# Transformer block with context attention, self-attention and feed-forward layers

A Trainium2 kernel in raw Bass, and a series of changes to it. Each change is traced through the code, then its result is given.

The kernel runs a block of attention and feed-forward layers over two batches of 512 queries, with one hand-written instruction stream per engine. PE computes projections, scores, weighted sums and transposes into the PSUM banks ST, M, PV and DEN; ACT takes exponentials and copies sums out; DVE handles maxima and inverses; Pool sets constants and rearranges operands. The first attention has heads of width 8 and packs four heads into the four 32-partition quadrants, with the last 26 keys of each head in a unit of their own. Ring claims and counted semaphores order every reuse of a bank or buffer, and several views share the bytes of PT, V and R at different times. Matmuls called hold keep PE busy between dependent steps and write zeros into a bank that is free at that point.

## The inputs

The reference program's inputs, by name, type and shape:

~~~text
x: float32 [2, 512, 128]
ctx_768: float32 [2, 154, 96]
L0_xattn_Wq: float32 [128, 128]
L0_xattn_bq: float32 [128]
L0_xattn_Wk: float32 [96, 128]
L0_xattn_bk: float32 [128]
L0_xattn_Wv: float32 [96, 128]
L0_xattn_bv: float32 [128]
L0_xattn_Wo: float32 [128, 128]
L0_xattn_bo: float32 [128]
L0_xattn_ln_g: float32 [128]
L0_xattn_ln_b: float32 [128]
L0_xattn_W1: float32 [128, 512]
L0_xattn_b1: float32 [512]
L0_xattn_W2: float32 [512, 128]
L0_xattn_b2: float32 [128]
L1_xattn_Wq1: float32 [128, 1024]
L1_xattn_Wk1: float32 [128, 1024]
L1_xattn_Wv1: float32 [128, 1024]
L1_xattn_Wo1: float32 [1024, 128]
L1_xattn_bo1: float32 [128]
L1_xattn_Wq2: float32 [128, 1024]
L1_xattn_Wk2: float32 [96, 1024]
L1_xattn_Wv2: float32 [96, 1024]
L1_xattn_Wo2: float32 [1024, 128]
L1_xattn_bo2: float32 [128]
L1_xattn_Wp: float32 [128, 1024]
L1_xattn_bp: float32 [1024]
L1_xattn_Wf: float32 [512, 128]
L1_xattn_bf: float32 [128]
L1_xattn_g1: float32 [128]
L1_xattn_b1: float32 [128]
L1_xattn_g2: float32 [128]
L1_xattn_b2: float32 [128]
L1_xattn_g3: float32 [128]
L1_xattn_b3: float32 [128]
~~~

## The kernel

This version passes the check below. Parts that the changes do not touch are left out, as marked.

~~~python
import itertools
from contextlib import ExitStack
import concourse.bass as bass
from concourse import mybir
P = 128
D = 128
B = 2
N = 512
NT = B * N // P
TB = N // P
C = 96
S = 154
SC = S // 2
S1 = P
S2 = S - S1
H = 16
HD0 = D // H
HD = 64
INNER = H * HD
FF = 4 * D
EPS = 1e-5
NPAIR = B * H // 2
PAIRS = H // 2
NG = 2 * NPAIR
HN = N // 2
# ... lines 26 to 28 left out
ALU = mybir.AluOpType
ACT = mybir.ActivationFunctionType
AX = mybir.AxisListType.X
COL = dict(bq0=0, bk0=4, nq0=8, nk0=9, ln_g=10, ln_b=11, b1=12, g1=16, c1=17, g2=18, c2=19, g3=20, c3=21, bp=22, low=30, bv0=31)
NCOL = 32
ROW = dict(bo0=0, b20=1, bo1=2, bo2=3, bf=4)
def build(nc, a, out):
    ctx = ExitStack()
    with ctx:
        def sb(name, shape, dt=F32):
            return ctx.enter_context(nc.sbuf_tensor(name, shape, dt))
        def sem(name):
            return ctx.enter_context(nc.semaphore(name))
# ... lines 42 to 46 left out
        X = sb("X", [P, NT, D])
        O = sb("O", [P, NT, D])
        XC = sb("XC", [P, NT, D])
# ... lines 50 to 58 left out
        R = sb("R", [P, 3, 2, 2, N], F32R)
        PT = sb("PT", [P, 2, 8, N])
        V = sb("V", [P, NT, INNER])
        AT = sb("AT", [P, 8, B * N])
        psums = sb("psums", [P, 4, 2, N])
        maxw = sb("maxw", [P, 2, TB, P])
        mrows = sb("mrows", [P, 2, N], F32R)
        onesr = sb("onesr", [P, P], F32R)
        denw = sb("denw", [P, PAIRS // 2, 32])
        sel = sb("sel", [P, PAIRS, P], F32R)
        recw = sb("recw", [P, N], F32R)
        st6 = sb("st6", [P, TB, 6])
        mv = sb("mv", [P, TB, 2])
        rstd = sb("rstd", [P, TB, 1])
        work = sb("work", [P, 2, N])
        lnv = sb("lnv", [P, TB, 1])
        recs = work[:, 0, :]
        zeros = work[:, 0, 0:P]
        Rflat = R[:, :, :, :, :].rearrange("p a b c n -> p (a b c n)")
        Q0 = Rflat[:, 0:4 * B * N].rearrange("p (t n) -> p t n", t=4)
        K0 = Rflat[:, 4096:4096 + 4 * B * S].rearrange("p (t b k) -> p t b k", t=4, b=B)
        K0d = [v.rearrange("p (t k) -> p t k", t=4) for v in (Rflat[:, 5328:5328 + 4 * P], recw[:, :])]
        PT0 = PT[:, :, 0:5, :]
        selflat = psums[:, 0, :, :].rearrange("p h n -> p (h n)")
        wo0 = psums[:, 3, 1, 0:D]
        Vflat = V[:, :, :].rearrange("p t n -> p (t n)")
        V0all = Vflat[:, 0:1280]
        V0last = PT[:, 0, 5:7, :].rearrange("p c n -> p (c n)")
        V0cells = V0all.rearrange("p (k u w) -> p k u w", u=4, w=16)
        wq0 = Vflat[:, 1600:2112].rearrange("p (t n) -> p t n", t=4)
        wk0 = Vflat[0:C, 2112:2624].rearrange("p (t n) -> p t n", t=4)
        wv0 = Vflat[0:C, 2624:2752]
        maxw0 = maxw[:, :, :, :].rearrange("p b t (a g f) -> p b t a g f", a=2, g=2)
        PT1 = PT[:, :, :, :].rearrange("p a (c h) n -> p a c h n", h=2)
        def whole0(n, half):
            k = n % 3
            at = 2752 + 2664 * half + 2 * N * k
            return Vflat[:, at:at + (2 * N if k < 2 else 4 * S)]
        ST = [ctx.enter_context(nc.psum_tensor(f"ST{i}", [P, 2, N], F32)) for i in range(2)]
        PV = ctx.enter_context(nc.psum_tensor("PV", [P, N], F32))
        DEN = ctx.enter_context(nc.psum_tensor("DEN", [P, N], F32))
        M = [ctx.enter_context(nc.psum_tensor(f"M{i}", [P, N], F32)) for i in range(2)]
        ld = {k: sem(f"ld_{k}") for k in ("xT0", "xT1", "wq0", "wk0", "ctxT", "wv0", "cols", "rows", "x", "ident", "wo0", "sel",
                                          "w1", "w2", "wq1", "wk1", "wv1", "wo1", "wq2", "wk2", "wv2", "wo2", "wp", "wf")}
        q0_done = sem("q0_done")
        full_done = sem("full_done")
        half_done = sem("half_done")
        split_done = [sem("split0_done"), sem("split1_done")]
        k0d_zero = sem("k0d_zero")
        k0d_done = sem("k0d_done")
        full_v = sem("full_v")
        v0_done = sem("v0_done")
        v0_ready = sem("v0_ready")
        v0_zero = sem("v0_zero")
        v0_last = sem("v0_last")
        consts_set = sem("consts_set")
        maxw_zero = sem("maxw_zero")
        pad_zero = sem("pad_zero")
        warm_set = sem("warm_set")
        m_full = sem("m_full")
        m_free = sem("m_free")
        t_full = sem("t_full")
        mrow_set = sem("mrow_set")
        m0_full = sem("m0_full")
        m0_free = sem("m0_free")
        t0_full = sem("t0_full")
        less0 = sem("less0")
        st0_done = sem("st0_done")
        exp0_done = sem("exp0_done")
        pv0_done = sem("pv0_done")
        cp0_done = sem("cp0_done")
        tn0_full = sem("tn0_full")
        inv0_done = sem("inv0_done")
        mul0_done = sem("mul0_done")
        back0_full = sem("back0_full")
        norm0_done = sem("norm0_done")
# ... lines 135 to 152 left out
        def pair(g):
            ph = self_att if g < NPAIR else cross_att
            return ph, g - ph.first
        def maxima_units(g):
            return range(TB if g < NPAIR else 2)
        VALUES = {6: (0, TB), 7: (0, TB + 2), 9: (1, 0), 10: (1, 1), 12: (1, 2), 13: (1, 3)}
        SPREADS = {9: (None, 0), 10: (None, 1), 11: (2, 3), 18: (None, 0), 19: (1, 2), 20: (3, None),
# ... lines 160 to 189 left out
        ring, side, max_bank, turn0_bank = {}, {}, [], {}
        def bank(key):
            return ST[ring[key]]
        def half_bank(key):
            return M[side[key]][:, :] if key in side else ST[ring[key]][:, 0, :]
        def head(h):
            return slice(HD * h, HD * (h + 1))
        def split_parts(n):
            b, k = n // 3, n % 3
            if k < 2:
                return Q0[:, 2 * k:2 * k + 2, b * N:(b + 1) * N], 2 * N, COL["nq0"]
            return K0[:, :, b, 0:S], 4 * S, COL["nk0"]
        def proj0_bank(n, t):
            b, k = n // 3, n % 3
            if n < 2:
                return bank(("q0", n))[:, t % 2, :]
            pairs = (M[0], M[1]) if n in (2, 4) else (PV, DEN)
            return pairs[t % 2][:, :] if k < 2 else pairs[t // 2][:, (t % 2) * S:(t % 2 + 1) * S]
        half0_bank = (PV, DEN)
        scores0_bank = {}
        def scores0_count(n, u):
            return 5 * n + u + 1 if n < TB else 5 * TB + 3 * (n - TB) + u + 1
        def wide0(n):
            return n <= TB
        def second_bank(b):
            return DEN[:, :] if b == 0 else half_bank(("w2", b))
        def gated_bank(n):
            if n % 2 == 0:
                return M[0][:, :], M[1][:, :]
            if n == 3:
                return PV[:, :], DEN[:, :]
            return bank(("wp", n))[:, 0, :], bank(("wp", n))[:, 1, :]
        def rows_of(b, half=None):
            return (TB * b, TB) if half is None else (TB * b + TB // 2 * half, TB // 2)
        def queries_of(half):
            return slice(N + HN * half, N + HN * (half + 1))
        block = ctx.enter_context(nc.Block())
        @block.tensor
        def _(pe):
            s_uses, m_uses, m_count = [], [], [0]
            seen = set()
            def claim(key, freed, count):
                k = len(s_uses)
                if k >= 2:
                    pe.wait_ge(*s_uses[k - 2])
                s_uses.append((freed, count))
                ring[key] = k % 2
                return ST[k % 2]
# ... lines 238 to 247 left out
            def claim_half(key, freed, count, among_maxima):
                if not among_maxima:
                    return claim(key, freed, count)[:, 0, :]
                side[key] = len(m_uses) % 2
                return claim_m(freed, count)[:, :]
            def loaded(*keys):
                for key in keys:
                    if key not in seen:
                        seen.add(key)
                        pe.wait_ge(ld[key], 16)
            def hold(count, dst):
                for _ in range(count):
                    pe.matmul(dst[:, 0:N // 2], zeros, work[:, 1, 0:N // 2], start=True, stop=True)
# ... lines 261 to 281 left out
            def values0():
                loaded("wv0")
                pe.wait_ge(pad_zero, 1)
                u = claim("v0", v0_ready, 1)[:, 0, :]
                for b in range(B):
                    k = b * S
                    pe.matmul(u[:, b * D:(b + 1) * D], ctxT[:, k:k + S1], wv0, start=True, stop=True)
                    for g in range(4):
                        at, w = slice(2 * D + 32 * b, 2 * D + 32 * b + 32), slice(32 * g, 32 * g + 32)
                        ins = pe.matmul(u[w, at], ctxT[:, k + S1:k + S1 + 32], wv0[:, w], start=True, stop=True)
                ins.then_inc(v0_done, 1)
            def scores_max0(dst, n, qt, g):
                b, t = n // TB, n % TB
                q = slice(b * N + qt * P, b * N + (qt + 1) * P)
                return pe.matmul(dst[:, (qt % 2) * S:(qt % 2 + 1) * S], Q0[32 * g:32 * g + 24, t, q],
                                 K0[32 * g:32 * g + 24, t, b, 0:S], start=True, stop=True)
            def maxima0(n, *units):
                pe.wait_ge(split_done[n // TB], 3)
                if wide0(n):
                    for k in units:
                        u = claim(("m0", n, k), m0_free, TB * n + k + 1)
                        for v in range(2):
                            for a in range(2):
                                ins = scores_max0(u[:, a], n, 2 * (k // 2) + v, 2 * (k % 2) + a)
                        ins.then_inc(m0_full, 1)
                else:
                    for k in units[::2]:
                        m = claim_m(), claim_m()
                        for v in range(2):
                            for a in range(2):
                                ins = scores_max0(m[a], n, 2 * (k // 4) + v, k % 4 + a)
                                if v == 1:
                                    ins.then_inc(m_full, 1)
            def turn0(n):
                if wide0(n):
                    loaded("ident")
                    pe.wait_ge(m0_free, TB * (n + 1))
                    m = claim(("turn0", n), less0, n + 1)[:, 0, :]
                else:
                    pe.wait_ge(m_free, m_count[0])
                    turn0_bank[n] = len(m_uses) % 2
                    m = claim_m(less0, n + 1)
                for qt in range(TB):
                    ins = pe.transpose(m[:, qt * P:(qt + 1) * P], maxw[:, n % 2, qt, :], ident[:, :])
                ins.then_inc(t0_full, 1)
            def scores0(n, *units):
                b, t = n // TB, n % TB
                q = slice(b * N, (b + 1) * N)
                for u in units:
                    if u == 0:
                        pe.wait_ge(less0, n + 1)
                    done = scores0_count(n, u)
                    if b == 0:
                        scores0_bank[n, u] = len(m_uses) % 2
                        claim_m(exp0_done, done)
                        dst = (M[scores0_bank[n, u]][:, :],)
                        heads = (u,) if u < 4 else ()
                    else:
                        s = claim(("s0", n, u), exp0_done, done)
                        dst = (s[:, 0, :], s[:, 1, :])
                        heads = (2 * u, 2 * u + 1) if u < 2 else ()
                    for v, g in enumerate(heads):
                        r = slice(32 * g, 32 * g + 28)
                        ins = pe.matmul(dst[v], K0[r, t, b, 0:S1], Q0[r, t, q], start=True, stop=True)
                    if not heads:
                        pe.wait_ge(k0d_done, 4 * (b + 1))
                        ins = pe.matmul(dst[0], K0d[b][:, t, :], Q0[:, t, q], start=True, stop=True)
                    ins.then_inc(st0_done, 1)
            def weigh0(n, c):
                b, t = n // TB, n % TB
                units = 5 if b == 0 else 3
                pe.wait_ge(exp0_done, scores0_count(n, units - 2 + c))
                if n == 0 and c == 0:
                    pe.wait_ge(full_done, 6)
                if b == 1 and t % 2 == 0 and c == 0:
                    pe.wait_ge(cp0_done, t // 2 + 1)
                if n == 6 and c == 0:
                    pe.wait_ge(w2_read, 1)
                if c == 0:
                    for g in range(4):
                        at = b * 512 + g * P + 32 * t
                        pe.matmul(half0_bank[t // 2][32 * g:32 * g + 32, :], V0all[:, at:at + 32], PT0[:, n % 2, g, :],
                                  start=(t % 2 == 0), stop=False)
                else:
                    if n == 0:
                        pe.wait_ge(v0_last, 5)
                    at = (b * TB + t) * P
                    pe.matmul(half0_bank[t // 2][:, :], V0last[:, at:at + P], PT0[:, n % 2, 4, :],
                              start=False, stop=(t % 2 == 1)).then_inc(pv0_done, 1)
            def to_queries0(b, s):
                pe.wait_ge(cp0_done, 2 * b + s + 1)
                u = claim(("n0", b, s), mul0_done, 2 * b + s + 1)
                for qt in range(TB):
                    at = b * N + qt * P
                    ins = pe.transpose(u[:, 0, qt * P:(qt + 1) * P], AT[:, 5 + s, at:at + P], ident[:, :])
                ins.then_inc(tn0_full, 1)
            def back0(b):
                pe.wait_ge(mul0_done, 2 * b + 2)
                u = claim_half(("b0", b), norm0_done, b + 1, b == 1)
                for qt in range(TB):
                    at = b * N + qt * P
                    ins = pe.transpose(u[:, qt * P:(qt + 1) * P], AT[:, 7, at:at + P], ident[:, :])
                ins.then_inc(back0_full, 1)
            def out0(b):
                loaded("wo0")
                pe.wait_ge(norm0_done, b + 1)
                u = claim_half(("o", 0, b), o_read[0], b + 1, b == 1)
                for t in range(TB):
                    ins = pe.matmul(u[:, t * P:(t + 1) * P], AT[:, 4, (TB * b + t) * P:(TB * b + t + 1) * P], wo0,
                                    start=True, stop=True)
                ins.then_inc(o_done[0], 1)
            def turn(n, b, among_maxima=True):
                pe.wait_ge(xc_done[n], b + 1)
                u = claim_half(("t", n, b), xn_done[n], b + 1, among_maxima)
                for t in range(TB):
                    ins = pe.transpose(u[:, t * P:(t + 1) * P], XC[:, TB * b + t, :], ident[:, :])
                ins.then_inc(t_done[n], 1)
# ... lines 399 to 401 left out
                for n in (2 * b, 2 * b + 1):
                    u = claim(("w1", n), gelu_done, 2 * (n + 1))
                    for mm in range(2):
                        m = 2 * (n % 2) + mm
                        ins = pe.matmul(u[:, mm, :], w1[:, m * P:(m + 1) * P], xnT[:, b * N:(b + 1) * N], start=True, stop=True)
                    ins.then_inc(w1_done, 1)
                    if n == 0:
                        maxima0(6, 4, 5)
                    if n == 1:
                        maxima0(6, 6, 7)
                        weigh0(5, 1)
            def second(b):
                loaded("w2")
                pe.wait_ge(gelu_done, 4 * (b + 1))
                u = second_bank(b)[:, :] if b == 0 else claim_half(("w2", b), w2_read, b + 1, True)
                for t in range(TB):
                    for m in range(4):
                        ins = pe.matmul(u[:, t * P:(t + 1) * P], AT[:, m, (TB * b + t) * P:(TB * b + t + 1) * P], w2[:, m, :],
                                        start=(m == 0), stop=(m == 3))
                        if b == 0 and 4 * t + m in (7, 9, 11, 13):
                            k = 4 * t + m - 7
                            maxima0(7, k, k + 1)
                    if b == 0 and t == 0:
                        turn0(6)
                    if b == 0 and t == 1:
                        scores0(6, 0, 1)
                ins.then_inc(w2_done, 1)
            pe.wait_ge(warm_set, 1)
            hold(2, DEN)
            loaded("xT0", "wq0")
            queries0(0)
            queries0(1)
            loaded("ctxT", "wk0")
            keys0(2)
            loaded("xT1")
            queries0(3)
            values0()
            hold(2, bank("v0")[:, 1, :])
            maxima0(0, 0, 1)
            queries0(4, 0)
            maxima0(0, 2)
            queries0(4, 1)
            maxima0(0, 3)
            keys0(5)
            maxima0(1, 0)
            turn0(0)
            for n in range(TB):
                maxima0(n + 1, 1)
                if n > 0:
                    weigh0(n - 1, 0)
                else:
                    hold(HOLD0, bank(("turn0", 0))[:, 1, :])
                scores0(n, 0, 1)
                maxima0(n + 1, 2)
                if n > 0:
                    weigh0(n - 1, 1)
                else:
                    pe.wait_ge(full_done, 6)
                    hold(HOLD0, PV)
                scores0(n, 2, 3)
                maxima0(n + 1, 3)
                scores0(n, 4)
                if n < TB - 1:
                    maxima0(n + 2, 0)
                turn0(n + 1)
            to_queries0(0, 0)
            maxima0(5, 0, 1)
            weigh0(3, 0)
            maxima0(5, 2, 3)
            weigh0(3, 1)
            scores0(4, 0)
            maxima0(5, 4, 5)
            to_queries0(0, 1)
            back0(0)
            scores0(4, 1)
            maxima0(5, 6, 7)
            out0(0)
            scores0(4, 2)
            turn0(5)
            weigh0(4, 0)
            scores0(5, 0, 1)
            maxima0(6, 0, 1)
            weigh0(4, 1)
            turn(0, 0, False)
            maxima0(6, 2, 3)
            weigh0(5, 0)
            scores0(5, 2)
            hidden(0)
            second(0)
            turn0(7)
            scores0(6, 2)
            weigh0(6, 0)
            scores0(7, 0)
            weigh0(6, 1)
            scores0(7, 1)
            turn(1, 0, False)
            weigh0(7, 0)
            scores0(7, 2)
            def values(n, t, among_maxima=False):
                r, src, w = (P, xnT, Wv) if n == 0 else (SC, ctxT, Wv[0:C, :])
                if among_maxima:
                    u = [claim_half(("v", n, t, v), va_done[n], t + 1, True) for v in range(2)]
# ... lines 504 to 520 left out
            def head_max(g, c, h):
                ph, i = pair(g)
                if c == 0 and h == 0:
                    pe.wait_ge(ph.hi, i + 1)
                r = R[:, g % 3, 0]
                m = claim_m()
                for qt, at in ((c, 0),) if ph is self_att else ((2 * c, 0), (2 * c + 1, S)):
                    ins = pe.matmul(m[:, at:at + ph.NK], r[head(h), 0, qt * P:(qt + 1) * P], r[head(h), 1, 0:ph.NK],
                                    start=True, stop=True)
                ins.then_inc(m_full, 1)
            def scores_max(g, c):
                for h in range(2):
                    head_max(g, c, h)
            def turn_pair(g):
                pe.wait_ge(m_free, m_count[0])
                u = claim(("turn", g), mrow_set, g + 1)
                for qt in range(TB):
                    ins = pe.transpose(u[:, 0, qt * P:(qt + 1) * P], maxw[:, g % 2, qt, :], ident[:, :])
                ins.then_inc(t_full, 1)
            def scores(g, c, unit=None, at=0):
                ph, i = pair(g)
                u = claim(("st", g, c), ph.exp, ph.units * i + c + 1)
                k = slice(c * ph.KC, (c + 1) * ph.KC)
                for n in range(4):
                    beside = unit is not None and n == at
                    if beside:
                        head_max(g + 1, unit, 0)
                    if c == 0 and n == 0:
                        pe.wait_ge(ph.lo, i + 1)
                    if c == 0 and n == 3:
                        pe.wait_ge(mrow_set, g + 1)
                    for h in (1, 0) if beside else (0, 1):
                        if n < 3:
                            part_k, part_q = ((0, 0), (0, 1), (1, 0))[n]
                            ins = pe.matmul(u[0:ph.KC, h, :], R[head(h), g % 3, part_k, 1, k], R[head(h), g % 3, part_q, 0, :],
                                            start=(n == 0), stop=False)
                        else:
                            ins = pe.matmul(u[0:ph.KC, h, :], onesr[head(h), 0:ph.KC], mrows[head(h), g % 2, :],
                                            start=False, stop=True)
                    if beside:
                        head_max(g + 1, unit, 1)
                ins.then_inc(ph.st, 1)
            def weigh(g, c):
                ph, i = pair(g)
                b, j = i // PAIRS, i % PAIRS
                pe.wait_ge(ph.exp, i * ph.units + c + 1)
                if c == 0 and g in (0, PAIRS, NPAIR):
                    pe.wait_ge(va_done[g // NPAIR], 4 if g == NPAIR else TB * (b + 1))
                if c == 0 and g >= 1:
                    old, o = pair(g - 1)
                    pe.wait_ge(old.pvs, o + 1)
                for h in range(2):
                    ins = pe.matmul(PV[head(h), :], V[0:ph.KC, b * ph.NC + c, (2 * j + h) * HD:(2 * j + h + 1) * HD],
                                    PT1[0:ph.KC, g % 2, c, h, :], start=(c == 0), stop=(c == ph.NC - 1))
                if c == ph.NC - 1:
                    ins.then_inc(ph.pv, 1)
            def denominators(g):
# ... lines 578 to 581 left out
                pe.wait_ge(ph.sum, i + 1)
                if j == 1 and g >= PAIRS:
                    pe.wait_ge(rec_done, g // PAIRS)
                for q in range(4):
                    ins = pe.matmul(DEN[32 * q:32 * q + 32, :], denw[0:ph.KC, j // 2, :], psums[0:ph.KC, (g - 1 + q // 2) % 4, q % 2, :],
                                    start=(j == 1), stop=(j == PAIRS - 1))
                ins.then_inc(ph.den, 1)
            def last_denominators():
                g = NG - 1
                pe.wait_ge(cross_att.sum, NPAIR - 1)
                for q in range(2):
                    pe.matmul(DEN[32 * q:32 * q + 32, :], denw[0:SC, PAIRS // 2 - 1, :], psums[0:SC, (g - 1) % 4, q, :],
                              start=False, stop=True)
                for c in range(2):
                    for h in range(2):
                        ins = pe.matmul(DEN[64 + 32 * h:96 + 32 * h, :], denw[0:SC, PAIRS // 2 - 1, :], PT1[0:SC, g % 2, c, h, :],
                                        start=False, stop=(c == 1))
                ins.then_inc(cross_att.den, 1)
            def spread_inverse(k, m, among_maxima=False):
                pe.wait_ge(recw_done, k + 1)
                done = 4 * k + m + 1
# ... lines 603 to 651 left out
            def turn_last(half):
                pe.wait_ge(xc_done[3], half + 2)
                first, count = rows_of(1, half)
                for t in range(count):
                    ins = pe.transpose(M[half][:, t * P:(t + 1) * P], XC[:, first + t, :], ident[:, :])
                ins.then_inc(t_done[3], 1)
# ... lines 658 to 666 left out
            def last_product(dst, first, count):
                for t in range(count):
                    at = (first + t) * P
                    for m in range(4):
                        ins = pe.matmul(dst[:, t * P:(t + 1) * P], AT[:, m, at:at + P], wf[:, m, :], start=(m == 0), stop=(m == 3))
                ins.then_inc(wf_done, 1)
# ... lines 673 to 696 left out
            def side_before(g):
# ... lines 698 to 706 left out
                if g == 30:
                    turn(3, 0, False)
            def side_behind(g):
                if g == 0:
# ... lines 711 to 719 left out
                if g in (6, 7):
                    values(0, VALUES[g][1] + 1, True)
                if g in SPREADS and SPREADS[g][1] is not None:
                    spread_inverse(g // 8 - 1, SPREADS[g][1], True)
                if g in (12, 20):
# ... lines 725 to 729 left out
            def attention():
                start_attention()
                for g in range(NG - 1):
# ... lines 733 to 742 left out
                    if g == 21:
                        turn(2, 1, False)
                all_scores(NG - 1)
            attention()
# ... lines 747 to 759 left out
            pe.wait_ge(glu_done, 4)
            last_product(PV[:, :], *rows_of(0))
            turn_last(1)
            for half in range(2):
# ... lines 764 to 770 left out
            def load(key, dst, src):
                sp.dma_start(dst, src).then_inc(ld[key], 16)
# ... lines 773 to 807 left out
        def _(pool):
            steps = [0]
            def link(ins):
                steps[0] += 1
                ins.then_inc(pool_step, 1)
                pool.wait_ge(pool_step, steps[0])
            pool.memset(ctxT[:, B * S:B * S + 8], 0.0).then_inc(pad_zero, 1)
            pool.memset(maxw[:, :, :, :], 0.0).then_inc(maxw_zero, 1)
            link(pool.memset(V0all, 0.0))
            pool.memset(V0cells[:, :, ::3, HD0:HD0 + 1], 1.0).then_inc(v0_zero, 1)
            for b in range(B):
                pool.memset(K0d[b].bitcast(F32), 0.0).then_inc(k0d_zero, 1)
            link(pool.memset(onesr[:, :].bitcast(F32), 0.0))
            for h in range(2):
                link(pool.memset(onesr[HD * h:HD * h + 1, :].bitcast(F32), 1.0))
            link(pool.memset(denw[:, :, :], 0.0))
            link(pool.memset(denw[:, 0, :], 1.0))
            for j in range(1, PAIRS // 2):
                for k in (j, 16 + j):
                    link(pool.memset(denw[:, 0, k:k + 1], 0.0))
                    pool.memset(denw[:, j, k:k + 1], 1.0)
            pool.memset(V0last, 0.0).then_inc(v0_last, 1)
            pool.wait_ge(ld["sel"], 16)
            pool.tensor_copy(sel[:, :, :].rearrange("p j m -> p (j m)"), selflat).then_inc(consts_set, 1)
            pool.wait_ge(consts_set, 1)
            def diagonal0(b):
                pool.wait_ge(split_done[b], 3)
                for g in range(4):
                    r = slice(32 * g, 32 * g + 32)
                    pool.tensor_copy(K0d[b][r, :, 32 * g:32 * g + S2], K0[r, :, b, S1:S]).then_inc(k0d_done, 1)
                pool.wait_ge(k0d_done, 4 * (b + 1))
            def diagonal_values0():
                pool.wait_ge(v0_ready, 1)
                pool.wait_ge(v0_last, 1)
                pool.wait_ge(split_done[1], 2)
                cells = V0last.rearrange("p (k n) -> p k n", n=P)
                for g in range(4):
                    r = slice(32 * g, 32 * g + S2)
                    pool.tensor_copy(cells[r, :, 32 * g:32 * g + 32],
                                     V0all[r, 1024:1280].rearrange("p (n w) -> p n w", w=32)).then_inc(v0_last, 1)
                pool.wait_ge(v0_last, 5)
            pool.wait_ge(k0d_zero, B)
            diagonal0(0)
            for n in range(3, 6):
                if n == 5:
                    diagonal_values0()
                pool.wait_ge(half_done, n + 1)
                dst = split_parts(n)[0]
                w = S if n % 3 == 2 else N
                pool.tensor_tensor(dst, whole0(n, 1).rearrange("p (t k) -> p t k", k=w),
                                   whole0(n, 0).rearrange("p (t k) -> p t k", k=w), ALU.add).then_inc(split_done[1], 1)
            diagonal0(1)
            pool.wait_ge(ld["x"], 16)
            pool.wait_ge(ld["rows"], 16)
            for t in range(NT):
                ins = pool.tensor_tensor(X[:, t, :], X[:, t, :], rows[:, ROW["b20"], :], ALU.add)
            link(ins)
            def add_first(b):
                pool.wait_ge(o_read[0], b + 1)
                x = X[:, TB * b:TB * (b + 1), :]
                pool.tensor_tensor(x, x, O[:, TB * b:TB * (b + 1), :], ALU.add).then_inc(resid_done, 1)
            add_first(0)
            def add_bias(n, name, b, half=None):
                if n == 1:
                    pool.wait_ge(xc_done[1], b + 1)
                first, count = rows_of(b, half)
                for t in range(first, first + count):
# ... lines 875 to 927 left out
        def _(act):
            steps = [0]
            def link(ins):
                steps[0] += 1
                ins.then_inc(act_step, 1)
                act.wait_ge(act_step, steps[0])
# ... lines 934 to 936 left out
            def whole(n):
                act.wait_ge(q0_done, n + 1)
                if n >= 3:
                    act.wait_ge(split_done[0], n - 2)
                k = n % 3
                dst = whole0(n, 0)
                for t in (2 * k,) if n < 2 else (2 * k, 2 * k + 1) if k < 2 else range(4):
                    w, at, bias = (N, t % 2, COL["bq0"] + t) if k < 2 else (S, t, COL["bk0"] + t)
                    ins = act.activation(dst[:, at * w:(at + 1) * w], proj0_bank(n, t), ACT.Identity, bias=cols[:, bias:bias + 1])
                ins.then_inc(full_done, 1)
            def lead0(n):
# ... lines 948 to 959 left out
            def exponentials0(n, *units):
                for u in units:
                    act.wait_ge(st0_done, scores0_count(n, u))
                    if n >= 2 and u == 0:
                        act.wait_ge(pv0_done, n - 1)
                    if n < TB:
                        ins = act.activation(PT0[:, n % 2, u, :], M[scores0_bank[n, u]][:, :], ACT.Exp, scale=HD0 ** -0.5)
                    elif u < 2:
                        ins = act.activation(PT0[:, n % 2, 2 * u:2 * u + 2, :], bank(("s0", n, u))[:, :, :], ACT.Exp,
                                             scale=HD0 ** -0.5)
                    else:
                        ins = act.activation(PT0[:, n % 2, 4, :], bank(("s0", n, u))[:, 0, :], ACT.Exp, scale=HD0 ** -0.5)
                    ins.then_inc(exp0_done, 1)
            def values0():
                act.wait_ge(v0_done, 1)
                act.wait_ge(v0_zero, 1)
                u = bank("v0")[:, 0, :]
                for b in range(B):
                    act.activation(V0cells[:, 8 * b:8 * b + 8, ::3, 0:HD0],
                                   u[:, b * D:(b + 1) * D].rearrange("p (k t e) -> p k t e", t=2, e=HD0), ACT.Copy)
                    at = 2 * D + 32 * b
                    ins = act.activation(V0cells[:, 16 + 2 * b:18 + 2 * b, ::3, 0:HD0],
                                         u[:, at:at + 32].rearrange("p (k t e) -> p k t e", t=2, e=HD0), ACT.Copy)
                ins.then_inc(v0_ready, 1)
            def copy_half0(b, s):
                act.wait_ge(pv0_done, TB * b + 2 * s + 2)
                act.activation(AT[:, 5 + s, b * N:(b + 1) * N], half0_bank[s][:, :], ACT.Copy).then_inc(cp0_done, 1)
            def values_bias0(b):
                act.wait_ge(back0_full, b + 1)
                act.activation(AT[:, 4, b * N:(b + 1) * N], half_bank(("b0", b)), ACT.Identity,
                               bias=cols[:, COL["bv0"]:COL["bv0"] + 1]).then_inc(norm0_done, 1)
# ... lines 991 to 998 left out
            def root(n, b):
                act.wait_ge(var_done[n], b + 1)
                link(act.activation(lnv[:, :, :], mv[:, :, 1:2], ACT.Ln))
                act.activation(rstd[:, :, :], lnv[:, :, :], ACT.Exp, scale=-0.5).then_inc(rs_done[n], 1)
            def scale_features(n, b):
                g, c = ((COL["ln_g"], COL["ln_b"]), (COL["g1"], COL["c1"]), (COL["g2"], COL["c2"]), (COL["g3"], COL["c3"]))[n]
                turned = half_bank(("t", n, b))
                act.wait_ge(t_done[n], b + 1)
                act.activation(xnT[:, b * N:(b + 1) * N], turned, ACT.Identity,
                               scale=cols[:, g:g + 1], bias=cols[:, c:c + 1]).then_inc(xn_done[n], 1)
            def values(n, t, among_maxima=False):
                r = P if n == 0 else SC
                act.wait_ge(v_done[n], t + 1)
# ... lines 1012 to 1027 left out
            def maxima_rows(g):
                act.wait_ge(t_full, g + 1)
                act.activation(mrows[:, g % 2, :], bank(("turn", g))[:, 0, :], ACT.Copy).then_inc(mrow_set, 1)
            def exponentials(g, c):
                ph, i = pair(g)
# ... lines 1033 to 1039 left out
            def weighted(g):
                ph, i = pair(g)
                act.wait_ge(ph.pv, i + 1)
                b, j = i // PAIRS, i % PAIRS
                act.activation(AT[:, j, b * N:(b + 1) * N], PV[:, :], ACT.Copy).then_inc(ph.pvs, 1)
            def inverse_guess(k):
                act.wait_ge((self_att, cross_att)[k // B].den, PAIRS // 2 * (k % B + 1))
                if k >= 1:
                    act.wait_ge(recw_done, k)
                link(act.activation(work[:, 1, :], DEN[:, :], ACT.Ln))
                act.activation(work[:, 0, :], work[:, 1, :], ACT.Exp, scale=-1.0).then_inc(guess_done, 1)
# ... lines 1051 to 1096 left out
            def gate(n):
                act.wait_ge(wp_done, n + 1)
                act.activation(PT[:, 0, 4 + n, :], gated_bank(n)[0], ACT.Gelu,
                               bias=cols[:, COL["bp"] + 4 + n:COL["bp"] + 5 + n]).then_inc(gate_done, 1)
            def root_last(half):
                s = rows_of(0, half)[0]
                s = slice(s, s + TB // 2)
                act.wait_ge(var_done[3], half + 2)
                link(act.activation(lnv[:, s, :], mv[:, s, 1:2], ACT.Ln))
                act.activation(rstd[:, s, :], lnv[:, s, :], ACT.Exp, scale=-0.5).then_inc(rs_done[3], 1)
            def scale_last(half):
                act.wait_ge(t_done[3], half + 2)
                act.activation(xnT[:, queries_of(half)], M[half][:, 0:HN], ACT.Identity, scale=cols[:, COL["g3"]:COL["g3"] + 1],
                               bias=cols[:, COL["c3"]:COL["c3"] + 1]).then_inc(xn_done[3], 1)
            def gates_last(half, k):
                act.wait_ge(wp_done, TB + 2 * half + k + 1)
                for w in range(2):
                    m = 2 * k + w
                    act.activation(PT[:, 1, 4 + m, HN * half:HN * (half + 1)], bank(("wpl", half, k))[:, 0, HN * w:HN * (w + 1)],
                                   ACT.Gelu, bias=cols[:, COL["bp"] + 4 + m:COL["bp"] + 5 + m]).then_inc(gate_done, 1)
# ... lines 1117 to 1160 left out
        def _(dve):
            steps, ring = [0], [0]
            def link(ins):
                steps[0] += 1
                ins.then_inc(dve_step, 1)
                dve.wait_ge(dve_step, steps[0])
            def row(name):
                return rows[:, ROW[name], :]
            def take():
                k = ring[0]
                ring[0] += 1
                dve.wait_ge(m_full, k + 1)
                return M[max_bank[k]]
            dve.memset(work[:, :, :], 0.0).then_inc(warm_set, 1)
            dve.wait_ge(ld["cols"], 16)
            def full0(n):
                t = 2 * n + 1
                dve.wait_ge(q0_done, n + 1)
                dve.tensor_scalar(whole0(n, 0)[:, N:2 * N], proj0_bank(n, t), cols[:, COL["bq0"] + t:COL["bq0"] + t + 1], None,
                                  ALU.add).then_inc(full_v, 1)
            def split0(n):
                dve.wait_ge(half_done, n + 1)
                dst, w, mask = split_parts(n)
                k = S if n == 2 else N
                lead, full = (whole0(n, half).rearrange("p (t k) -> p t k", k=k) for half in (1, 0))
                dve.scalar_tensor_tensor(dst, lead, cols[:, mask:mask + 1], full, ALU.mult, ALU.add).then_inc(split_done[0], 1)
            full0(0)
            full0(1)
            for n in range(3):
                split0(n)
            def maxima0(n, *units):
                t = n % TB
                for k in units:
                    if wide0(n):
                        dve.wait_ge(m0_full, TB * n + k + 1)
                        q = 2 * (k // 2)
                        dve.tensor_reduce(maxw0[:, n % 2, q:q + 2, k % 2, :, 24 + t].rearrange("p v a -> p a v"),
                                          bank(("m0", n, k))[:, :, 0:2 * S].rearrange("p a (v k) -> p a v k", v=2), AX, ALU.max,
                                          negate=True).then_inc(m0_free, 1)
                    else:
                        q, g = 2 * (k // 4), k % 4
                        dve.tensor_reduce(maxw0[:, n % 2, q:q + 2, g // 2, g % 2, 24 + t],
                                          take()[:, 0:2 * S].rearrange("p (v k) -> p v k", v=2), AX, ALU.max,
                                          negate=True).then_inc(m_free, 1)
# ... lines 1205 to 1245 left out
            def tiles(u):
                return u.rearrange("p (t d) -> p t d", t=TB)
            def half(b):
                return slice(TB * b, TB * (b + 1))
# ... lines 1250 to 1308 left out
            def inverse(k):
                dve.wait_ge(guess_done, k + 1)
                dve.tensor_tensor(work[:, 1, :], DEN[:, :], work[:, 0, :], ALU.mult).then_inc(rec_done, 1)
                dve.wait_ge(rec_done, k + 1)
                link(dve.scalar_tensor_tensor(work[:, 0, :], work[:, 1, :], -2.0, work[:, 0, :], ALU.add, ALU.mult))
            def inverse_split(k):
                link(dve.tensor_copy(recw[:, :], recs[:, :]))
                dve.scalar_tensor_tensor(recw[:, :], recw[:, :].bitcast(F32), cols[:, COL["low"]:COL["low"] + 1], recs[:, :],
                                         ALU.mult, ALU.add).then_inc(recw_done, 1)
            def normalise(k, m, among_maxima=False):
                ph, b = (self_att, cross_att)[k // B], k % B
                dve.wait_ge(spread_done, 4 * k + m + 1)
# ... lines 1321 to 1368 left out
            def glu(n):
                dve.wait_ge(gate_done, n + 1)
                dve.scalar_tensor_tensor(AT[:, n, 0:N], gated_bank(n)[1], cols[:, COL["bp"] + n:COL["bp"] + n + 1], PT[:, 0, 4 + n, :],
                                         ALU.add, ALU.mult).then_inc(glu_done, 1)
# ... lines 1373 to 1378 left out
            def add_rows(x, dst, count, done):
                dve.tensor_tensor(x, dst.rearrange("p (t d) -> p t d", t=count), x, ALU.add).then_inc(done, 1)
# ... lines 1381 to 1394 left out
            def final(k, src, first, count):
                dve.wait_ge(wf_done, k + 1)
                dve.wait_ge(bias_done[3], k + 1)
                add_rows(X[:, first:first + count, :], src[:, 0:count * P], count, y_done)
# ... lines 1399 to 1417 left out
def kernel(**inputs):
# ... lines 1419 to 1421 left out
    def get(name):
        return np.ascontiguousarray(inputs[name])
# ... lines 1424 to 1465 left out
    for name, array in arrays.items():
        array = np.ascontiguousarray(array)
        feed[f"in_{name}"] = array
        args[name] = nc.dram_tensor(f"in_{name}", array.shape, mybir.dt.from_np(array.dtype), kind="ExternalInput").ap()
    out = nc.dram_tensor("out_y", (B, N, D), F32, kind="ExternalOutput").ap()
# ... lines 1471 to 1474 left out
~~~

## The check

Each version is built for the chip and then run in the instruction-level simulator with its race detector on. The run must end, and the outputs must be finite and agree with the reference within bounds. A version can fail by a data race (a PSUM bank conflict among them), a semaphore race, a deadlock, NaN or inf, wrong values, a read of memory that it has not written, or a refusal by the build. The simulator fills memory that was never written with NaN and refuses most reads of bytes that still belong to an earlier tile.

## Change 1, to the kernel above

This one passes the check and is taken as given; a later change starts from it.

~~~diff
--- before.py
+++ after.py
@@ -110,7 +110,6 @@
         v0_done = sem("v0_done")
         v0_ready = sem("v0_ready")
         v0_zero = sem("v0_zero")
-        v0_last = sem("v0_last")
         consts_set = sem("consts_set")
         maxw_zero = sem("maxw_zero")
         pad_zero = sem("pad_zero")
@@ -357,17 +356,16 @@
                     pe.wait_ge(cp0_done, t // 2 + 1)
                 if n == 6 and c == 0:
                     pe.wait_ge(w2_read, 1)
-                if c == 0:
-                    for g in range(4):
-                        at = b * 512 + g * P + 32 * t
-                        pe.matmul(half0_bank[t // 2][32 * g:32 * g + 32, :], V0all[:, at:at + 32], PT0[:, n % 2, g, :],
-                                  start=(t % 2 == 0), stop=False)
-                else:
-                    if n == 0:
-                        pe.wait_ge(v0_last, 5)
-                    at = (b * TB + t) * P
-                    pe.matmul(half0_bank[t // 2][:, :], V0last[:, at:at + P], PT0[:, n % 2, 4, :],
-                              start=False, stop=(t % 2 == 1)).then_inc(pv0_done, 1)
+                for g in range(4):
+                    if c == 0:
+                        r, at, p = slice(0, S1), b * 512 + g * P + 32 * t, PT0[:, n % 2, g, :]
+                    else:
+                        r, at = slice(32 * g, 32 * g + S2), 1024 + b * P + 32 * t
+                        p = PT0[r, n % 2, 4, :]
+                    ins = pe.matmul(half0_bank[t // 2][32 * g:32 * g + 32, :], V0all[r, at:at + 32], p,
+                                    start=(t % 2 == 0 and c == 0), stop=(t % 2 == 1 and c == 1))
+                if c == 1:
+                    ins.then_inc(pv0_done, 1)
             def to_queries0(b, s):
                 pe.wait_ge(cp0_done, 2 * b + s + 1)
                 u = claim(("n0", b, s), mul0_done, 2 * b + s + 1)
@@ -826,7 +824,6 @@
                 for k in (j, 16 + j):
                     link(pool.memset(denw[:, 0, k:k + 1], 0.0))
                     pool.memset(denw[:, j, k:k + 1], 1.0)
-            pool.memset(V0last, 0.0).then_inc(v0_last, 1)
             pool.wait_ge(ld["sel"], 16)
             pool.tensor_copy(sel[:, :, :].rearrange("p j m -> p (j m)"), selflat).then_inc(consts_set, 1)
             pool.wait_ge(consts_set, 1)
@@ -836,21 +833,9 @@
                     r = slice(32 * g, 32 * g + 32)
                     pool.tensor_copy(K0d[b][r, :, 32 * g:32 * g + S2], K0[r, :, b, S1:S]).then_inc(k0d_done, 1)
                 pool.wait_ge(k0d_done, 4 * (b + 1))
-            def diagonal_values0():
-                pool.wait_ge(v0_ready, 1)
-                pool.wait_ge(v0_last, 1)
-                pool.wait_ge(split_done[1], 2)
-                cells = V0last.rearrange("p (k n) -> p k n", n=P)
-                for g in range(4):
-                    r = slice(32 * g, 32 * g + S2)
-                    pool.tensor_copy(cells[r, :, 32 * g:32 * g + 32],
-                                     V0all[r, 1024:1280].rearrange("p (n w) -> p n w", w=32)).then_inc(v0_last, 1)
-                pool.wait_ge(v0_last, 5)
             pool.wait_ge(k0d_zero, B)
             diagonal0(0)
             for n in range(3, 6):
-                if n == 5:
-                    diagonal_values0()
                 pool.wait_ge(half_done, n + 1)
                 dst = split_parts(n)[0]
                 w = S if n % 3 == 2 else N
~~~

## Change 2, to the kernel above

This one passes the check and is taken as given; some later changes start from it.

~~~diff
--- before.py
+++ after.py
@@ -420,6 +420,9 @@
                                         start=(m == 0), stop=(m == 3))
                         if b == 0 and 4 * t + m in (7, 9, 11, 13):
                             k = 4 * t + m - 7
+                            if k == 0:
+                                pe.wait_ge(cp0_done, 3)
+                            hold(1, PV)
                             maxima0(7, k, k + 1)
                     if b == 0 and t == 0:
                         turn0(6)
@@ -446,6 +449,7 @@
             maxima0(1, 0)
             turn0(0)
             for n in range(TB):
+                hold(1, bank(("turn0", n))[:, 1, :])
                 maxima0(n + 1, 1)
                 if n > 0:
                     weigh0(n - 1, 0)
@@ -460,6 +464,9 @@
                     hold(HOLD0, PV)
                 scores0(n, 2, 3)
                 maxima0(n + 1, 3)
+                if n == 3:
+                    pe.wait_ge(cp0_done, 1)
+                hold(1, DEN if n < 3 else PV)
                 scores0(n, 4)
                 if n < TB - 1:
                     maxima0(n + 2, 0)
@@ -479,6 +486,7 @@
             scores0(4, 2)
             turn0(5)
             weigh0(4, 0)
+            hold(2, DEN)
             scores0(5, 0, 1)
             maxima0(6, 0, 1)
             weigh0(4, 1)
~~~

## Change 3, on top of change 2

This one passes the check and is taken as given; a later change starts from it.

~~~diff
--- before.py
+++ after.py
@@ -420,9 +420,6 @@
                                         start=(m == 0), stop=(m == 3))
                         if b == 0 and 4 * t + m in (7, 9, 11, 13):
                             k = 4 * t + m - 7
-                            if k == 0:
-                                pe.wait_ge(cp0_done, 3)
-                            hold(1, PV)
                             maxima0(7, k, k + 1)
                     if b == 0 and t == 0:
                         turn0(6)
@@ -449,7 +446,6 @@
             maxima0(1, 0)
             turn0(0)
             for n in range(TB):
-                hold(1, bank(("turn0", n))[:, 1, :])
                 maxima0(n + 1, 1)
                 if n > 0:
                     weigh0(n - 1, 0)
@@ -479,6 +475,7 @@
             scores0(4, 0)
             maxima0(5, 4, 5)
             to_queries0(0, 1)
+            hold(1, DEN)
             back0(0)
             scores0(4, 1)
             maxima0(5, 6, 7)
~~~

## Change 4, on top of change 1

~~~diff
--- before.py
+++ after.py
@@ -110,6 +110,7 @@
         v0_done = sem("v0_done")
         v0_ready = sem("v0_ready")
         v0_zero = sem("v0_zero")
+        v0_last = sem("v0_last")
         consts_set = sem("consts_set")
         maxw_zero = sem("maxw_zero")
         pad_zero = sem("pad_zero")
@@ -824,6 +825,7 @@
                 for k in (j, 16 + j):
                     link(pool.memset(denw[:, 0, k:k + 1], 0.0))
                     pool.memset(denw[:, j, k:k + 1], 1.0)
+            pool.memset(V0last, 0.0).then_inc(v0_last, 1)
             pool.wait_ge(ld["sel"], 16)
             pool.tensor_copy(sel[:, :, :].rearrange("p j m -> p (j m)"), selflat).then_inc(consts_set, 1)
             pool.wait_ge(consts_set, 1)
@@ -833,9 +835,21 @@
                     r = slice(32 * g, 32 * g + 32)
                     pool.tensor_copy(K0d[b][r, :, 32 * g:32 * g + S2], K0[r, :, b, S1:S]).then_inc(k0d_done, 1)
                 pool.wait_ge(k0d_done, 4 * (b + 1))
+            def diagonal_values0():
+                pool.wait_ge(v0_ready, 1)
+                pool.wait_ge(v0_last, 1)
+                pool.wait_ge(split_done[1], 2)
+                cells = V0last.rearrange("p (k n) -> p k n", n=P)
+                for g in range(4):
+                    r = slice(32 * g, 32 * g + S2)
+                    pool.tensor_copy(cells[r, :, 32 * g:32 * g + 32],
+                                     V0all[r, 1024:1280].rearrange("p (n w) -> p n w", w=32)).then_inc(v0_last, 1)
+                pool.wait_ge(v0_last, 5)
             pool.wait_ge(k0d_zero, B)
             diagonal0(0)
             for n in range(3, 6):
+                if n == 5:
+                    diagonal_values0()
                 pool.wait_ge(half_done, n + 1)
                 dst = split_parts(n)[0]
                 w = S if n % 3 == 2 else N
~~~

The change brings back the semaphore v0_last, the zeroing of V0last and diagonal_values0, while weigh0 keeps reading V0all directly. Two things are to be checked: whether Pool's writes to V0last are ordered before later writes to the same bytes of PT with no PE wait on v0_last, and whether diagonal_values0 finishes reading V0all before V is rewritten.

Pool increments `v0_last` once with the memset of V0last and four times in `diagonal_values0`. `pool.wait_ge(v0_last, 5)` stands before the add of n == 5, whose `.then_inc(split_done[1], 1)` is the third. PE meets `pe.wait_ge(split_done[n // TB], 3)` in `maxima0(n + 2, 0)` of pass n == 2, so all five writes have landed there. V0last is chunks 5 and 6 of PT half 0. PT0 ends at chunk 4, and the next contents are PT1 cells (2, 1) and (3, 0), taken from banks that `scores` fills later on PE. The split_done wait therefore orders these writes.

`diagonal_values0` reads columns 1024 to 1279, which are V[:, 1, 0:256]. ACT refills V behind `act.wait_ge(v_done[n], t + 1)`, and PE's `values` is defined only below `scores0(7, 2)`, past the same wait. The copies have finished reading by then.

Pool's wait for v0_ready closes no circle: PE waits for it itself, at the second claim after `claim("v0", v0_ready, 1)`, before it asks for split_done[1].

Verdict: it passes the check.

Result: the version passed the check.

## Change 5, on top of change 2

~~~diff
--- before.py
+++ after.py
@@ -464,9 +464,6 @@
                     hold(HOLD0, PV)
                 scores0(n, 2, 3)
                 maxima0(n + 1, 3)
-                if n == 3:
-                    pe.wait_ge(cp0_done, 1)
-                hold(1, DEN if n < 3 else PV)
                 scores0(n, 4)
                 if n < TB - 1:
                     maxima0(n + 2, 0)
@@ -479,6 +476,7 @@
             scores0(4, 0)
             maxima0(5, 4, 5)
             to_queries0(0, 1)
+            hold(1, DEN)
             back0(0)
             scores0(4, 1)
             maxima0(5, 6, 7)
~~~

The change removes the hold before scores0(n, 4) and its cp0_done wait for n == 3, and adds one hold on DEN after to_queries0(0, 1). Two things are to be checked: whether later PE writes to PV are ordered behind copy_half0(0, 0) without the removed wait, and whether the sum in DEN has been copied to AT before the new hold overwrites it.

`copy_half0` waits for `pv0_done, TB * b + 2 * s + 2`, which is 2, 4, 6 and 8 for its four calls. After weigh0(1, 1) closes the sum in PV, weigh0(2, ·) and weigh0(3, ·) write DEN, while maxima, scores and transposes go to ST and M. The next PE write to PV is weigh0(4, 0). Ahead of it PE has passed to_queries0(0, 1), which waits for cp0_done 2. Only four weigh0 sums have counted in pv0_done by then, so those two counts are copies (0, 0) and (0, 1). PV is ordered, and `hold(1, PV)` in second keeps its own wait for 3.

DEN's sum starts in weigh0(2, 0) and closes in weigh0(3, 1). The same wait for 2 stands ahead of the new hold, so copy (0, 1) has moved DEN into AT[:, 6, 0:N]. The hold's `start=True` clears bits that no open sum needs: weigh0(4, ·) and weigh0(5, ·) use PV, and second(0) writes DEN with `start=(m == 0)`.

Verdict: it passes the check.

Result: the version passed the check.

## Change 6, on top of change 3

~~~diff
--- before.py
+++ after.py
@@ -475,7 +475,6 @@
             scores0(4, 0)
             maxima0(5, 4, 5)
             to_queries0(0, 1)
-            hold(1, DEN)
             back0(0)
             scores0(4, 1)
             maxima0(5, 6, 7)
@@ -483,7 +482,6 @@
             scores0(4, 2)
             turn0(5)
             weigh0(4, 0)
-            hold(2, DEN)
             scores0(5, 0, 1)
             maxima0(6, 0, 1)
             weigh0(4, 1)
~~~

The change removes the hold on DEN before back0(0) and the two holds on DEN before scores0(5, 0, 1). Two things are to be checked: whether the next users of DEN, second(0) and weigh0(6, 0), start their own sums whatever DEN held before, and whether the waits in back0 and scores0 order their accesses without the removed matmuls.

`second_bank(0)` is DEN, and second(0) writes four column groups of 128, each with `start=(m == 0)`. A start clears the written bits of the whole bank in the quadrants it writes, here all four, but the four matmuls of one group are issued before the next group starts, so no partial sum is lost. weigh0(6, 0) has t == 2, hence `start=(t % 2 == 0)` is true in each of the four quadrants over all 512 columns. Neither user depends on zeros in DEN. second(0) follows the cp0_done wait for 2 in to_queries0(0, 1), which covers the copy of DEN, and weigh0(6, 0) waits for `w2_read, 1`.

`hold` contains no wait and no then_inc, so every count stays the same. back0(0) waits for mul0_done 2, and its claim waits for the slot of scores0(4, 0), exp0_done 21. scores0(5, 0, 1) waits for less0 6; its two claims wait for o_read[0] 1, from out0(0), and exp0_done 23, from scores0(4, 2). The removed matmuls ordered none of these accesses.

Verdict: it passes the check.

Result: the version passed the check.

## Change 7, on top of change 2

~~~diff
--- before.py
+++ after.py
@@ -479,6 +479,7 @@
             scores0(4, 0)
             maxima0(5, 4, 5)
             to_queries0(0, 1)
+            hold(1, DEN)
             back0(0)
             scores0(4, 1)
             maxima0(5, 6, 7)
~~~

The change adds one hold on DEN between to_queries0(0, 1) and back0(0). Two things are to be checked: whether the cp0_done wait in to_queries0(0, 1) covers the copy of DEN that must precede the hold, and whether no sum that still needs its has_written bits is open in DEN at that point.

to_queries0(0, 1) begins with `pe.wait_ge(cp0_done, 2 * b + s + 1)`, here 2. The four calls of copy_half0 wait for pv0_done 2, 4, 6 and 8, and at this point PE has issued only weigh0(0, 1) to weigh0(3, 1), four increments. The two counts can therefore come only from copies (0, 0) and (0, 1). Copy (0, 1) reads `half0_bank[1]`, which is DEN, and its increment comes on completion of the activation. The hold stands behind that wait in PE's stream, so the copy has finished.

The sum in DEN starts with weigh0(2, 0) and closes with weigh0(3, 1), t == 3 and c == 1. The hold writes zeros to 256 columns and clears the bits of the bank in all four quadrants. weigh0(4, ·) and weigh0(5, ·) have t // 2 == 0 and accumulate in PV. The next DEN writers are `hold(2, DEN)` and second(0), which start anew. No sum loses its bits, and back0(0) keeps its wait for mul0_done 2.

Verdict: it passes the check.

Result: the version passed the check.
